# A change to a kernel

A Trainium2 kernel in raw Bass. Each change is traced through the code before it is run; then its result is given, and at the end why.

## The inputs

The reference program's inputs, by name, type and shape:

~~~text
x: float32 [64, 32, 128]
itok_B_0_7: int32 [64]
itok_B_6_14: int32 [64]
L0_cond_Wi: float32 [8, 128, 512]
L0_cond_bi: float32 [8, 512]
L0_cond_Wo: float32 [8, 512, 128]
L0_cond_bo: float32 [8, 128]
L0_cond_gamma: float32 [8, 128]
L0_cond_beta: float32 [8, 128]
L1_cond_ln_g: float32 [128]
L1_cond_ln_b: float32 [128]
L1_cond_subj_emb: float32 [32, 64]
L1_cond_hyp_w1: float32 [64, 128]
L1_cond_hyp_b1: float32 [128]
L1_cond_hyp_w2: float32 [128, 128]
L1_cond_hyp_b2: float32 [128]
L1_cond_sty_w1: float32 [128, 64]
L1_cond_sty_b1: float32 [64]
L1_cond_sty_w2: float32 [64, 256]
L1_cond_sty_b2: float32 [256]
L1_cond_router_w: float32 [128, 8]
L1_cond_exp_w1: float32 [8, 128, 512]
L1_cond_exp_b1: float32 [8, 512]
L1_cond_exp_w2: float32 [8, 512, 128]
L1_cond_exp_b2: float32 [8, 128]
~~~

## The kernel

This version passes the check below. Parts that the changes do not touch are left out, as marked.

~~~python
from contextlib import ExitStack
import concourse.bass as bass
from concourse import mybir
F32 = mybir.dt.float32
F32R = mybir.dt.float32r
I32 = mybir.dt.int32
ALU = mybir.AluOpType
ACT = mybir.ActivationFunctionType
AX = mybir.AxisListType
P = 128
class Chain:
    def __init__(self, engine, semaphore):
        self.engine, self.semaphore, self.count, self.extra = engine, semaphore, 0, 0
    def mark(self, instruction):
        self.count += 1
        instruction.then_inc(self.semaphore, 1)
    def link(self, instruction):
        self.mark(instruction)
        self.engine.wait_ge(self.semaphore, self.count + self.extra)
    def enter(self, i, per_turn):
        self.start, self.per_turn, self.extra = self.count, per_turn, i * per_turn
    def leave(self, turns):
        assert self.count - self.start == self.per_turn, (self.count - self.start, self.per_turn)
        self.count, self.extra = self.start + turns * self.per_turn, 0
def build(nc, x, expert_of, subject_of, Wi, bi, Wo, bo, gamma, beta, ln_g, ln_b, subj_emb, hyp_w1, hyp_b1,
          hyp_w2, hyp_b2, sty_w1, sty_b1, sty_w2, sty_b2, router_w, exp_w1, exp_b1, exp_w2, exp_b2, out):
    NS, S, D = x.shape
    E, _, FF = Wi.shape
    NU, SE = subj_emb.shape
    SH, SH2 = sty_w1.shape
    N = NS * S
    FT = FF // P
    TT = N // P
    SPT = P // S
    C = 512
    NB = N // C
    SB = C // S
    TB = C // P
    G = 8
    CW = G * S
    NW = (NS - E) // G + E
    assert D == P and NW % 2 == 1
    SLOTS = 4
    NP = N + CW
    x_rows = x.rearrange("s t d -> (s t) d")
    out_rows = out.rearrange("s t d -> (s t) d")
    gate_rows = nc.dram_tensor("gate_rows", [NB, E * C], F32, kind="Internal").ap()
    def col(v):
        return v.rearrange("(p o) -> p o", o=1)
    with ExitStack() as ctx:
        def sb(name, shape, dt=F32):
            return ctx.enter_context(nc.sbuf_tensor(name, shape, dt))
        def sem(name):
            return ctx.enter_context(nc.semaphore(name))
        bank = [ctx.enter_context(nc.psum_tensor(f"bank{i}", [P, 512], F32)) for i in range(8)]
        ident = sb("ident", [P, P])
# ... lines 57 to 59 left out
        total = sb("total", [P, C])
        part_of_quarter = total[0:NS, :].rearrange("p (q n) -> p q n", q=SPT)
        minus_half = sb("minus_half", [P, SB])
# ... lines 63 to 74 left out
        out_sb = below[:].rearrange("p e n -> p (e n)")[:, 0:C].rearrange("p (t d) -> p t d", d=D)
# ... lines 76 to 88 left out
        PACK, FIELD = 3, NS + 1
# ... lines 90 to 95 left out
        row_index = sb("row_index", [P, TT], I32)
# ... lines 97 to 134 left out
        OWN = 2
# ... lines 136 to 145 left out
        weighted = sb("weighted", [P, 2, C])
        hh, hl = xh, xl
        stats = [sb(f"stats{i}", [P, TB, 6]) for i in (1, 2)]
        moments = [sb(f"moments{i}", [P, TB, 2]) for i in (1, 2)]
        spread = [sb(f"spread{i}", [P, TB]) for i in (1, 2)]
        normal = [sb(f"normal{i}", [P, TB, D]) for i in (1, 2)]
        scratch = sb("scratch", [P, 1])
        carrier = sb("carrier", [P, 1])
        block_index = sb("block_index", [P, TB], I32)
        sums = sb("sums", [P, SB])
        rt = sb("rt", [P, SB])
        rmax = sb("rmax", [P, TB])
        rprob = sb("rprob", [P, TB, E])
        rs = sb("rs", [P, 4, TB, E])
# ... lines 160 to 162 left out
        gates = early[:, 0:E * C].rearrange("p (e c) -> p e c", e=E)
        names = """ids expert_id subject_id params params_gbb params_late consts consts2 idx_mm idx_ready perm_ready hot_ready table_ready starts_ready dve_own dve_first act_own pool_own
            small_mm small_out style_mm style_out x_turned x_high x_ready pads
            wi_high wo_high wi_low wi_low_pool wo_low wo_low_pool hid_mm gelu_done split_high split_low out_mm win_done
            v_high v_low res_turned var1_ready rstd1_ready normed1 back1 scaled1 y_ready y_turned var2_ready
            rstd2_ready normed2 back2 affine time_centred time_squared time_var res_fetched fetched  time_root x_read film_done h_high h_low
            logits_mm rmax_done exp_done comb_ready comb_mm comb_copied gates_stored bias_mm total_init
            up_mm relu_done relu_high relu_high_v relu_low down_mm weighted_done added out_turned out_copied
            index_copied stored"""
        s = {name: sem(name) for name in names.split()}
        gathered = [sem(f"gathered{j}") for j in range(NB)]
        wi_landed = [sem(f"wi_landed{i}") for i in range(SLOTS)]
        wo_landed = [sem(f"wo_landed{i}") for i in range(SLOTS)]
        gates_loaded = [sem("gates_loaded0"), sem("gates_loaded1")]
        block = ctx.enter_context(nc.Block())
        L = E * FT
        whole = lambda m: ((m + 1) * SB - E) // G + E
        norm1_bank = (6, 7, 3, 3)
        STEPS = 2 * NW
        LAG = 3
# ... lines 183 to 187 left out
        ACT_HIGHS, DVE_HIGHS = highs_by_act(L - 1), highs_by_dve(L - 1)
        up_bank = [bank[0], bank[1], bank[2]]
        down_bank = [bank[4], bank[5]]
        def in_landed(q):
            return wi_landed[q % SLOTS], 16 * (q // SLOTS + 1)
        def out_landed(q):
            return wo_landed[q % SLOTS], 16 * (q // SLOTS + 1)
        def load_words(engine):
            return [engine.value_load(start_table[0:1, i:i + 1], min_val=0, max_val=FIELD ** PACK - 1)
                    for i in range(NW // PACK)]
        def start_of(engine, words, k):
            return engine.snap(words[k // PACK] // FIELD ** (k % PACK) % FIELD * S, min_val=0, max_val=N)
        def low_of(k, which):
            names, pool_has = {"in": (("wi_low", "wi_low_pool"), in_on_pool), "out": (("wo_low", "wo_low_pool"), out_on_pool)}[which]
            return s[names[pool_has(k)]], sum(pool_has(j) == pool_has(k) for j in range(k + 1))
        @block.sync
        def _(sp):
            sp.dma_start(ids_all[:], expert_of.partition_broadcast(P)).then_inc(s["ids"], 16)
            sp.dma_start(ids_col[:, 1:2], col(subject_of)).then_inc(s["subject_id"], 16)
            for dst, src in ((b1_r[:], exp_b1), (sw1[:], sty_w1), (sw2[:], sty_w2), (cols[:, SG:SG + 1], col(sty_b2[0:D])),
                             (cols[:, SBT:SBT + 1], col(sty_b2[D:2 * D])), (b2_r[:], exp_b2), (rw[:], router_w),
                             (cols[:, LG:LG + 1], col(ln_g)), (cols[:, LB:LB + 1], col(ln_b))):
                sp.dma_start(dst, src).then_inc(s["params_late"], 16)
            sp.wait_ge(s["table_ready"], 1)
            def slot_free(sp, q):
                if q >= SLOTS and q - SLOTS < NW:
                    sp.wait_ge(s["wi_high"], q - SLOTS + 1)
                    sp.wait_ge(*low_of(q - SLOTS, "in"))
                    sp.wait_ge(s["wo_high"], q - SLOTS + 1)
                    sp.wait_ge(*low_of(q - SLOTS, "out"))
                elif q >= SLOTS:
                    sp.wait_ge(s["v_high"], q - SLOTS - NW + 1)
                    sp.wait_ge(s["v_low"], q - SLOTS - NW + 1)
            for k in range(NW):
                slot = k % SLOTS
                e = sp.value_load(expert_table[0:1, k:k + 1], min_val=0, max_val=E - 1)
                slot_free(sp, k)
                sp.dma_start(wraw[:, slot, 0:FF], Wi[bass.ds(e, 1), :, :].rearrange("o p f -> p (o f)"))\
                    .then_inc(wi_landed[slot], 16)
                sp.dma_start(wraw[:, slot, FF:2 * FF].rearrange("p (t d) -> p t d", t=FT),
                             Wo[bass.ds(e, 1), :, :].rearrange("o (t p) d -> p (o t) d", p=P))\
                    .then_inc(wo_landed[slot], 16)
            def load_v(e):
                slot = (NW + e) % SLOTS
                slot_free(sp, NW + e)
                sp.dma_start(wraw[:, slot, 0:FF], exp_w1[e]).then_inc(wi_landed[slot], 16)
                sp.dma_start(wraw[:, slot, FF:2 * FF].rearrange("p (t d) -> p t d", t=FT),
                             exp_w2[e].rearrange("(t p) d -> p t d", p=P)).then_inc(wo_landed[slot], 16)
            def gates_trip(b):
                sp.wait_ge(s["comb_copied"], b + 1)
                sp.dma_start(gate_rows[b:b + 1, :].rearrange("o (e c) -> (o e) c", e=E), comb_t[:])\
                    .then_inc(s["gates_stored"], 16)
                sp.wait_ge(s["gates_stored"], 16 * (b + 1))
                for half in range(2):
                    if b:
                        sp.wait_ge(s["weighted_done"], E * (b - 1) + E // 2 * (half + 1))
                    w = E * C // 2
                    sp.dma_start(gates[:, half * E // 2:(half + 1) * E // 2, :].rearrange("p e c -> p (e c)"),
                                 gate_rows[b, half * w:(half + 1) * w].partition_broadcast(P))\
                        .then_inc(gates_loaded[half], 16)
            for e in range(E - 2):
                load_v(e)
            gates_trip(0)
            for e in range(E - 2, E):
                load_v(e)
            for b in range(1, NB):
                gates_trip(b)
        @block.gpsimd
        def _(pool):
# ... lines 257 to 266 left out
            for q in range(SPT):
                own.link(nc.gpsimd.iota(part_of_quarter[:, q, q * S:(q + 1) * S], pattern=[[0, S]], base=0,
                                        channel_multiplier=S, allow_small_or_imprecise_dtypes=True))
                own.link(nc.gpsimd.iota(part_in_sample[q * S:(q + 1) * S, :], pattern=[[1, 1]], base=0,
                                        channel_multiplier=1, allow_small_or_imprecise_dtypes=True))
            nc.gpsimd.memset(scratch[:], 0.0).then_inc(s["consts2"], 1)
            nc.gpsimd.memset(minus_half[:], -0.5)
            nc.gpsimd.memset(zero_cols, 0.0).then_inc(s["consts2"], 1)
            for i, src in enumerate((gamma, beta, bo)):
                pool.dma_start(gbb_r[:, i, :], src).then_inc(s["params_gbb"], 16)
            def gather(j):
                for t in range(j * TB, (j + 1) * TB):
                    pool.indirect_dma_start(xg[:, t, :], None, x_rows,
                                            bass.IndirectOffsetOnAxis(row_index[:, t:t + 1], 0)).then_inc(gathered[j], 16)
            def low_in(k):
                pool.wait_ge(s["hid_mm"], 2 * k - 4)
                pool.wait_ge(*in_landed(k))
                pool.wait_ge(s["wi_high"], k + 1)
                nc.gpsimd.tensor_tensor(wil[:, k % 3, :], wraw[:, k % SLOTS, 0:FF], wih[:, k % 3, :], ALU.subtract)\
                    .then_inc(s["wi_low_pool"], 1)
            def low_out(k):
                if k >= 3:
                    pool.wait_ge(s["out_mm"], 2 * k - 4)
                pool.wait_ge(*out_landed(k))
                pool.wait_ge(s["wo_high"], k + 1)
                nc.gpsimd.tensor_tensor(wol[:, k % 3, :], wraw[:, k % SLOTS, FF:], woh[:, k % 3, :], ALU.subtract)\
                    .then_inc(s["wo_low_pool"], 1)
            def root(m, norm):
                pool.wait_ge(s[f"var{norm}_ready"], m + 1)
                v = spread[norm - 1][:]
                nc.gpsimd.tensor_tensor(v, v, minus_half[:, 0:TB], ALU.pow).then_inc(s[f"rstd{norm}_ready"], 1)
            def root_time(m):
                pool.wait_ge(s["time_var"], m + 1)
                nc.gpsimd.tensor_tensor(rt[:], rt[:], minus_half[:], ALU.pow).then_inc(s["time_root"], 1)
            samples = lambda v: v.rearrange("p (a n) -> p a n", n=S)
            each = lambda v: v.unsqueeze(2).to_broadcast([P, SB, S])
            def add_beta(m):
                pool.wait_ge(s["scaled1"], m + 1)
                nc.gpsimd.tensor_tensor(samples(res[:, m * C:(m + 1) * C]), samples(scaled[:]),
                                        each(per_sample[:, 1, m * SB:(m + 1) * SB]), ALU.add).then_inc(s["y_ready"], 1)
            pool.wait_ge(s["idx_ready"], 1)
            for j in range(NB):
                gather(j)
# ... lines 310 to 317 left out
            def low_v(e):
                pool.wait_ge(s["v_high"], e + 1)
                nc.gpsimd.tensor_tensor(vl[e], wraw[:, (NW + e) % SLOTS, :], vh[:, e, :], ALU.subtract)\
                    .then_inc(s["v_low"], 1)
            def low_tokens(m):
                pool.wait_ge(s["h_high"], m + 1)
                nc.gpsimd.tensor_tensor(hl[:, bass.ds(m * C, C)], hf[:], hh[:, bass.ds(m * C, C)], ALU.subtract)\
                    .then_inc(s["h_low"], 1)
            def add(b, e):
                pool.wait_ge(s["weighted_done"], E * b + e + 1)
                if e:
                    pool.wait_ge(s["added"], E * b + e)
                else:
                    pool.wait_ge(s["total_init"], b + 1)
                nc.gpsimd.tensor_tensor(total[:], total[:], weighted[:, e % 2, :], ALU.add).then_inc(s["added"], 1)
            def scatter(b):
                pool.wait_ge(s["out_copied"], b + 1)
                nc.gpsimd.tensor_copy(block_index[:], row_index[:, bass.ds(b * TB, TB)]).then_inc(s["index_copied"], 1)
                pool.wait_ge(s["index_copied"], b + 1)
                nc.gpsimd.tensor_tensor(scratch[:], scratch[:], scratch[:], ALU.add)
                for t in range(TB):
                    pool.indirect_dma_start(out_rows, bass.IndirectOffsetOnAxis(block_index[:, t:t + 1], 0),
                                            out_sb[:, t, :], None).then_inc(s["stored"], 16)
            def experts(b, first, last):
                if first:
                    low_v(2)
                    add_beta(2)
                    low_v(3)
                else:
                    add(b - 1, E - 2)
                    add(b - 1, E - 1)
                if not last:
                    root(b + 1, 2)
                if not first:
                    scatter(b - 1)
                for e in range(E - 2):
                    if first and e == 3:
                        low_v(6)
                    if e == 3 and not last:
                        low_tokens(b + 1)
                    add(b, e)
                    if first and e in (0, 1, 3):
                        low_v({0: 4, 1: 5, 3: 7}[e])
                    if e == 1 and not last:
                        root_time(b + 1)
                    if first and e == 1:
                        root(3, 1)
                    if first and e == 3:
                        add_beta(3)
            add_beta(0)
            root(0, 2)
            root(1, 1)
            low_v(0)
            root_time(0)
            root(2, 1)
            add_beta(1)
            low_tokens(0)
            low_v(1)
            experts(0, True, False)
            with pool.Fori(1, NB - 1) as b:
                experts(b, False, False)
            experts(NB - 1, False, True)
            add(NB - 1, E - 2)
            add(NB - 1, E - 1)
            scatter(NB - 1)
            pool.wait_ge(s["stored"], 16 * TT)
        @block.vector
        def _(dve):
            own = Chain(dve, s["dve_own"])
            V = nc.vector
            dve.wait_ge(s["consts"], 4)
# ... lines 389 to 396 left out
            own.link(V.tensor_reduce(place[:], smaller[:], AX.X, ALU.add))
            V.tensor_scalar(perm[:], iota_row[0:NS, :], place[:, 0:1], None, ALU.is_equal).then_inc(s["perm_ready"], 1)
            V.tensor_scalar(hot_expert[:], iota_row[0:NS, 0:E], idf_col[:, 0:1], None, ALU.is_equal)\
                .then_inc(s["perm_ready"], 1)
# ... lines 401 to 443 left out
            def x_block(j):
                dve.wait_ge(s["x_high"], j + 1)
                bk = bank[6 + j % 2]
                V.tensor_tensor(xl[:, j * C:(j + 1) * C], bk[:], xh[:, j * C:(j + 1) * C], ALU.subtract)\
                    .then_inc(s["x_ready"], 1)
                if j == 0:
                    dve.wait_ge(s["small_out"], 3)
                V.tensor_tensor(xb[:, j * C:(j + 1) * C].rearrange("p (a n) -> p a n", n=S),
                                bk[:].rearrange("p (a n) -> p a n", n=S),
                                per_sample[:, 2, j * SB:(j + 1) * SB].unsqueeze(2).to_broadcast([P, SB, S]),
                                ALU.add).then_inc(s["x_read"], 1)
            def low_in(k):
                if k >= 3:
                    dve.wait_ge(s["hid_mm"], 2 * k - 4)
                dve.wait_ge(*in_landed(k))
                dve.wait_ge(s["wi_high"], k + 1)
                V.tensor_tensor(wil[:, k % 3, :], wraw[:, k % SLOTS, 0:FF], wih[:, k % 3, :], ALU.subtract)\
                    .then_inc(s["wi_low"], 1)
            def low_out(k):
                dve.wait_ge(*out_landed(k))
                dve.wait_ge(s["wo_high"], k + 1)
                V.tensor_tensor(wol[:, k % 3, :], wraw[:, k % SLOTS, FF:], woh[:, k % 3, :], ALU.subtract)\
                    .then_inc(s["wo_low"], 1)
            def split(j):
                dve.wait_ge(s["gelu_done"], 2 * (j + 1))
                a, h, l = (v[:, j % 4, :] for v in (act_f, act_h, act_l))
                V.tensor_copy(h, a).then_inc(s["split_high"], 1)
                dve.wait_ge(s["split_high"], j + 1)
                V.tensor_tensor(l, a, h, ALU.subtract).then_inc(s["split_low"], 1)
            def finish(k):
                start = start_of(dve, words, k)
                if k:
                    dve.wait_ge(s["win_done"], k)
                dve.wait_ge(s["out_mm"], 2 * (k + 1))
                V.tensor_tensor(res[:, bass.ds(start, CW)], down_bank[k % 2][:, 0:CW], xb[:, bass.ds(start, CW)], ALU.add)\
                    .then_inc(s["win_done"], 1)
# ... lines 480 to 483 left out
            def norm_bank(m, norm):
                return bank[6 if norm == 2 else norm1_bank[m]]
            def moments_of(m, norm, own=own):
                dve.wait_ge(s["res_turned" if norm == 1 else "y_turned"], m + 1)
                for t in range(TB):
                    own.mark(V.bn_stats(stats[norm - 1][:, t, :], tiles(norm_bank(m, norm)[:])[:, t, :]))
                dve.wait_ge(own.semaphore, own.count + own.extra)
                V.tensor_copy(carrier[:], iota_part[:])
                for t in range(TB):
                    own.mark(V.bn_aggr(moments[norm - 1][:, t, :], stats[norm - 1][:, t, :]))
                dve.wait_ge(own.semaphore, own.count + own.extra)
                V.tensor_scalar(spread[norm - 1][:], moments[norm - 1][:, :, 1], {1: 1e-12, 2: 1e-5}[norm], None, ALU.add)\
                    .then_inc(s[f"var{norm}_ready"], 1)
            def normalise(m, norm):
                dve.wait_ge(s[f"rstd{norm}_ready"], m + 1)
                if not (isinstance(m, int) and m == 0):
                    dve.wait_ge(s[f"back{norm}"], m)
                for t in range(TB):
                    ins = V.tensor_scalar(normal[norm - 1][:, t, :], tiles(norm_bank(m, norm)[:])[:, t, :],
                                          moments[norm - 1][:, t, 0:1], spread[norm - 1][:, t:t + 1],
                                          ALU.subtract, ALU.mult)
                ins.then_inc(s[f"normed{norm}"], 1)
            def scale_gamma(m):
                dve.wait_ge(s["back1"], m + 1)
                if m:
                    dve.wait_ge(s["y_ready"], m)
                V.tensor_tensor(samples(scaled[:]), samples(norm_bank(m, 1)[:]),
                                each(per_sample[:, 0, m * SB:(m + 1) * SB]), ALU.mult).then_inc(s["scaled1"], 1)
            def centre_time(m):
                dve.wait_ge(s["affine"], m + 1)
                own.link(V.tensor_reduce(sums[:], samples(t0[:]), AX.X, ALU.add))
                V.scalar_tensor_tensor(samples(t1[:]), each(sums[:]), -1.0 / S, samples(t0[:]), ALU.mult, ALU.add)\
                    .then_inc(s["time_centred"], 1)
            def var_time(m):
                dve.wait_ge(s["time_squared"], m + 1)
                own.link(V.tensor_reduce(rt[:], samples(sq[:]), AX.X, ALU.add))
                V.tensor_scalar(rt[:], rt[:], 1.0 / S, 1e-8, ALU.mult, ALU.add).then_inc(s["time_var"], 1)
            def film(m):
                dve.wait_ge(s["time_root"], m + 1)
                own.link(V.tensor_tensor(rt[:], rt[:], film_a[:, bass.ds(m * SB, SB)], ALU.mult))
                own.link(V.tensor_tensor(samples(t1[:]), samples(t1[:]), each(rt[:]), ALU.mult))
                if not (isinstance(m, int) and m == 0):
                    dve.wait_ge(s["h_low"], m)
                V.tensor_tensor(samples(hf[:]), samples(t1[:]), each(film_b[:, bass.ds(m * SB, SB)]), ALU.add)\
                    .then_inc(s["film_done"], 1)
            def router_max(m):
                logits = bank[6][:, 0:TB * E].rearrange("p (t e) -> p t e", e=E)
                dve.wait_ge(s["logits_mm"], m + 1)
                own.link(V.tensor_reduce(rmax[:], logits, AX.X, ALU.max))
                V.tensor_tensor(rprob[:], logits, perx(rmax[:]), ALU.subtract).then_inc(s["rmax_done"], 1)
# ... lines 534 to 536 left out
            def choose(own, probs, largest, hot):
                own.link(V.tensor_tensor(hot, probs, perx(largest), ALU.is_equal))
                own.link(V.scalar_tensor_tensor(hot, hot, -float(E), iota_e, ALU.mult, ALU.add))
                own.link(V.tensor_reduce(number_p, hot, AX.X, ALU.min))
                own.link(V.tensor_tensor(hot, hot, perx(number_p), ALU.is_equal))
            def router_probs(m, own=own):
                dve.wait_ge(s["exp_done"], m + 1)
                own.link(V.tensor_reduce(total_p, rprob[:], AX.X, ALU.add))
                own.link(V.reciprocal(scale_p, total_p))
                own.link(V.tensor_tensor(rprob[:], rprob[:], perx(scale_p), ALU.mult))
                own.link(V.tensor_reduce(largest1, rprob[:], AX.X, ALU.max))
            def router_first(m, own=own):
                choose(own, rprob[:], largest1, hot1)
            def router_second(m, own=own):
                own.link(V.scalar_tensor_tensor(rest, hot1, -2.0, rprob[:], ALU.mult, ALU.add))
                own.link(V.tensor_reduce(largest2, rest, AX.X, ALU.max))
                choose(own, rest, largest2, hot2)
            def router_gates(m, own=own):
                own.mark(V.tensor_tensor(pair, largest1, largest2, ALU.add))
                own.link(V.tensor_tensor(both, hot1, hot2, ALU.add))
                own.mark(V.reciprocal(scale_p, pair))
                own.link(V.tensor_tensor(both, both, rprob[:], ALU.mult))
                V.tensor_tensor(comb[:], both, perx(scale_p), ALU.mult).then_inc(s["comb_ready"], 1)
            def copy_gates(m, first):
                dve.wait_ge(s["comb_mm"], m + 1)
                if not first:
                    dve.wait_ge(s["gates_stored"], 16 * m)
                    dve.wait_ge(s["bias_mm"], m)
                V.tensor_copy(comb_t[:], bank[7][0:E, :]).then_inc(s["comb_copied"], 1)
            def init_total(b, first):
                dve.wait_ge(s["bias_mm"], b + 1)
                if not first:
                    dve.wait_ge(s["out_turned"], b)
                V.tensor_tensor(total[:], bank[3][:], res[:, bass.ds(b * C, C)], ALU.add).then_inc(s["total_init"], 1)
            def low_hidden(b, n):
                m = n % 4
                dve.wait_ge(s["relu_done"], L * b + n + 1)
                if high_on_act(n):
                    dve.wait_ge(s["relu_high"], ACT_HIGHS * b + highs_by_act(n))
                else:
                    V.tensor_copy(act_h[:, m, :], act_f[:, m, :]).then_inc(s["relu_high_v"], 1)
                    dve.wait_ge(s["relu_high_v"], DVE_HIGHS * b + highs_by_dve(n))
                V.tensor_tensor(act_l[:, m, :], act_f[:, m, :], act_h[:, m, :], ALU.subtract).then_inc(s["relu_low"], 1)
            def weigh(b, e, fresh=False):
                dve.wait_ge(s["down_mm"], L * b + FT * (e + 1))
                dve.wait_ge(gates_loaded[2 * e // E], 16 * (b + 1))
                if not (fresh and e < 2):
                    dve.wait_ge(s["added"], E * b + e - 1)
                V.tensor_tensor(weighted[:, e % 2, :], down_bank[e % 2][:], gates[:, e, :], ALU.mult)\
                    .then_inc(s["weighted_done"], 1)
            own_first = Chain(dve, s["dve_first"])
            def experts(b, first, last):
                for n in range(L):
                    low_hidden(b, n)
                    if n >= 8 and n % FT == 0:
                        weigh(b, n // FT - 2, first)
                    if n in (0, 4) and not first:
                        weigh(b - 1, E - 2 + n // FT)
                    if n == 10:
                        init_total(b, first)
                    if first and n < 4:
                        (router_probs, router_first, router_second, router_gates)[n](b, own_first)
                    if n == (6 if first else 2):
                        copy_gates(b, first)
                    if first and n == 2:
                        scale_gamma(2)
                    if first:
                        if n == 14:
                            moments_of(NB - 1, 1, own_first)
                        if n == 18:
                            normalise(NB - 1, 1)
                        if n == 22:
                            scale_gamma(NB - 1)
                    if not last:
                        if n == 5:
                            moments_of(b + 1, 2)
                        if n == 7:
                            normalise(b + 1, 2)
                        if n == 13:
                            centre_time(b + 1)
                        if n == 16:
                            var_time(b + 1)
                        if n == 19:
                            film(b + 1)
                        if n == 23:
                            router_max(b + 1)
                        if n == 26:
                            router_probs(b + 1)
                        if n == 27:
                            router_first(b + 1)
                        if n == 29:
                            router_second(b + 1)
                        if n == 30:
                            router_gates(b + 1)
# ... lines 631 to 654 left out
                    normalise(0, 1)
                if j == 26:
                    scale_gamma(0)
            normalise(0, 2)
            finish(NW - 2)
            finish(NW - 1)
            moments_of(1, 1)
            dve.wait_ge(s["style_out"], 8)
            own.link(V.tensor_tensor(film_a[:], soft[:, 0, :], soft[:, 1, :], ALU.add))
            own.link(V.tensor_scalar(film_a[:], film_a[:], 1e-8, None, ALU.add))
            centre_time(0)
            normalise(1, 1)
            var_time(0)
            moments_of(2, 1)
            scale_gamma(1)
            film(0)
            normalise(2, 1)
            router_max(0)
            before = own.count
            experts(0, True, False)
            per = own.count - before
            with dve.Fori(1, NB - 1) as b:
                own.enter(b - 1, per)
                experts(b, False, False)
            own.leave(NB - 2)
            experts(NB - 1, False, True)
            weigh(NB - 1, E - 2)
            weigh(NB - 1, E - 1)
        @block.scalar
        def _(act):
            A = nc.scalar
            def layer(n, dst, src, func, bias):
                act.wait_ge(s["style_mm"], n + 1)
                A.activation(dst, src, func, bias=bias).then_inc(s["style_out"], 1)
# ... lines 689 to 693 left out
            def x_high(j):
                act.wait_ge(s["x_turned"], j + 1)
                A.copy(xh[:, j * C:(j + 1) * C], bank[6 + j % 2][:]).then_inc(s["x_high"], 1)
            def high_in(k):
                if k >= 3:
                    act.wait_ge(s["hid_mm"], 2 * k - 4)
                act.wait_ge(*in_landed(k))
                A.copy(wih[:, k % 3, :], wraw[:, k % SLOTS, 0:FF]).then_inc(s["wi_high"], 1)
            def high_out(k):
                if k >= 3:
                    act.wait_ge(s["out_mm"], 2 * k - 4)
                act.wait_ge(*out_landed(k))
                A.copy(woh[:, k % 3, :], wraw[:, k % SLOTS, FF:]).then_inc(s["wo_high"], 1)
            def gelu(j):
                k, half = divmod(j, 2)
                act.wait_ge(s["hid_mm"], j + 1)
                if j >= 4:
                    act.wait_ge(s["out_mm"], j - 3)
                for i in range(2):
                    A.activation(act_f[:, j % 4, i * CW:(i + 1) * CW], bank[j % 4][:, i * CW:(i + 1) * CW], ACT.Gelu,
                                 bias=bi_c[:, 2 * half + i, k:k + 1]).then_inc(s["gelu_done"], 1)
            act.wait_ge(s["small_mm"], 1)
            A.copy(sorted_expert[:], bank[1][0:E, 0:NS]).then_inc(s["small_out"], 1)
            A.copy(sorted_subject[:], bank[1][0:NU, NS:2 * NS]).then_inc(s["small_out"], 1)
            act.wait_ge(s["small_mm"], 2)
            A.copy(per_sample[:], bank[2][:, 0:3 * NS].rearrange("p (a n) -> p a n", a=3)).then_inc(s["small_out"], 1)
            act.wait_ge(s["small_mm"], 3)
            A.copy(bi_c[:], bank[3][:, 0:FT * NW].rearrange("p (a n) -> p a n", a=FT)).then_inc(s["small_out"], 1)
            A.copy(b1_c[:], bank[4][:, 0:FT * E].rearrange("p (a n) -> p a n", a=FT)).then_inc(s["small_out"], 1)
            act.wait_ge(s["small_out"], 5)
            def softplus():
                act.wait_ge(s["style_out"], 7)
                A.activation(soft[:, 2, :], soft[:, 2, :], ACT.Exp, scale=-1.0).then_inc(s["act_own"], 1)
                act.wait_ge(s["act_own"], 1)
                A.activation(soft[:, 1, :], soft[:, 2, :], ACT.Ln, bias=1.0).then_inc(s["style_out"], 1)
            def high_v(e):
                act.wait_ge(*in_landed(NW + e))
                act.wait_ge(*out_landed(NW + e))
                A.copy(vh[:, e, :], wraw[:, (NW + e) % SLOTS, :]).then_inc(s["v_high"], 1)
            def fetch_res(m):
                act.wait_ge(s["win_done"], whole(m))
                if m:
                    act.wait_ge(s["res_turned"], m)
                A.copy(fetched_res[:], res[:, m * C:(m + 1) * C]).then_inc(s["res_fetched"], 1)
            def fetch_y(m):
                act.wait_ge(s["y_ready"], m + 1)
                if not (isinstance(m, int) and m == 0):
                    act.wait_ge(s["y_turned"], m)
                A.copy(fetched_y[:], res[:, bass.ds(m * C, C)]).then_inc(s["fetched"], 1)
            def affine(m):
                act.wait_ge(s["back2"], m + 1)
                A.activation(t0[:], bank[6][:], ACT.Identity, bias=cols[:, LB:LB + 1], scale=cols[:, LG:LG + 1])\
                    .then_inc(s["affine"], 1)
            def square_time(m):
                act.wait_ge(s["time_centred"], m + 1)
                A.activation(sq[:], t1[:], ACT.Square).then_inc(s["time_squared"], 1)
            def high_tokens(m):
                act.wait_ge(s["film_done"], m + 1)
                A.copy(hh[:, bass.ds(m * C, C)], hf[:]).then_inc(s["h_high"], 1)
            def exp_router(m):
                act.wait_ge(s["rmax_done"], m + 1)
                A.activation(rprob[:], rprob[:], ACT.Exp).then_inc(s["exp_done"], 1)
            def copy_out(b, first):
                act.wait_ge(s["out_turned"], b + 1)
                if not first:
                    act.wait_ge(s["stored"], 16 * TB * b)
                A.copy(out_sb, bank[7][:].rearrange("p (t d) -> p t d", t=TB)).then_inc(s["out_copied"], 1)
            def relu(b, n, fresh):
                e, ft = divmod(n, FT)
# ... lines 763 to 771 left out
            def experts(b, first, last):
                for n in range(L):
                    relu(b, n, first)
                    if first and n % FT == 1 and n // FT + 2 < E:
                        high_v(n // FT + 2)
                    if n == 10 and not first:
                        copy_out(b - 1, isinstance(b, int) and b == 1)
                    if not last:
                        if n == 0:
                            fetch_y(b + 1)
                        if n == 11:
                            affine(b + 1)
                        if n == 15:
                            square_time(b + 1)
                        if n == 21:
                            high_tokens(b + 1)
                        if n == 25:
                            exp_router(b + 1)
                    if first and n == 10:
                        fetch_res(NB - 1)
            act.wait_ge(s["params"], 7 * 16)
            act.wait_ge(s["params_late"], 9 * 16)
            act.wait_ge(s["style_mm"], 1)
            A.copy(se_t[:], bank[7][0:SE, 0:NS]).then_inc(s["style_out"], 1)
            layer(1, hyp_t[:], bank[7][:, NS:2 * NS], ACT.Relu, cols[:, HB1:HB1 + 1])
            x_high(0)
# ... lines 798 to 821 left out
                if j == 21:
                    fetch_res(0)
                if j == 26:
                    fetch_res(1)
                if j == 28:
                    fetch_y(0)
            high_v(0)
            fetch_res(2)
            softplus()
            affine(0)
            square_time(0)
            high_v(1)
            high_tokens(0)
            exp_router(0)
            experts(0, True, False)
            with act.Fori(1, NB - 1) as b:
                experts(b, False, False)
            experts(NB - 1, False, True)
            copy_out(NB - 1, False)
        @block.tensor
        def _(pe):
            T = nc.tensor
            mm = T.matmul
            pe.wait_ge(s["consts2"], 1)
            pe.wait_ge(s["perm_ready"], 1)
            for q in range(SPT):
# ... lines 848 to 866 left out
            def style(n, lhs, rhs, rows):
                if n:
                    pe.wait_ge(s["style_out"], n)
                mm(bank[7][0:rows, n * NS:(n + 1) * NS], lhs, rhs, start=True, stop=True).then_inc(s["style_mm"], 1)
            def turn_x(j):
                pe.wait_ge(gathered[j], 16 * TB)
                if j >= 2:
                    pe.wait_ge(s["x_read"], j - 1)
                if j == 1:
                    pe.wait_ge(s["style_out"], 7)
                for t in range(TB):
                    last = T.transpose(bank[6 + j % 2][:, t * P:(t + 1) * P], xg[:, j * TB + t, :], ident[:])
                last.then_inc(s["x_turned"], 1)
# ... lines 880 to 923 left out
            def turn_res(m):
                pe.wait_ge(s["res_fetched"], m + 1)
                if m < 2:
                    pe.wait_ge(s["x_read"], m + 3)
                elif m == 2:
                    pe.wait_ge(s["gelu_done"], 2 * STEPS)
                else:
                    pe.wait_ge(s["total_init"], 1)
                for t in range(TB):
                    last = T.transpose(bank[norm1_bank[m]][:, t * P:(t + 1) * P], fetched_res[:, t * P:(t + 1) * P], ident[:])
                last.then_inc(s["res_turned"], 1)
            def turn_y(m):
                pe.wait_ge(s["fetched"], m + 1)
                if isinstance(m, int) and m == 0:
                    pe.wait_ge(s["scaled1"], 1)
                else:
                    pe.wait_ge(s["rmax_done"], m)
                for t in range(TB):
                    last = T.transpose(bank[6][:, t * P:(t + 1) * P], fetched_y[:, t * P:(t + 1) * P], ident[:])
                last.then_inc(s["y_turned"], 1)
            def turn_back(m, norm):
                dst = bank[6 if norm == 2 else norm1_bank[m]]
                pe.wait_ge(s[f"normed{norm}"], m + 1)
                for t in range(TB):
                    last = T.transpose(dst[:, t * P:(t + 1) * P], normal[norm - 1][:, t, :], ident[:])
                last.then_inc(s[f"back{norm}"], 1)
            def route(m):
                pe.wait_ge(s["film_done"], m + 1)
                for t in range(TB):
                    last = mm(bank[6][:, t * E:(t + 1) * E], hf[:, t * P:(t + 1) * P], rw[:], start=True, stop=True)
                last.then_inc(s["logits_mm"], 1)
            def turn_gates(m):
                pe.wait_ge(s["comb_ready"], m + 1)
                pe.wait_ge(s["scaled1"], 2)
                for t in range(TB):
                    last = T.transpose(bank[7][0:E, t * P:(t + 1) * P], comb[:, t, :], ident[:])
                last.then_inc(s["comb_mm"], 1)
            def bias_out(m, first):
                pe.wait_ge(s["comb_copied"], m + 1)
                if first:
                    pe.wait_ge(s["params_late"], 9 * 16)
                    pe.wait_ge(s["scaled1"], NB - 1)
                else:
                    pe.wait_ge(s["scaled1"], NB)
                    pe.wait_ge(s["total_init"], m)
                mm(bank[3][:], b2_r[:], comb_t[:], start=True, stop=True).then_inc(s["bias_mm"], 1)
            def up_v(b, n, fresh=False):
# ... lines 971 to 986 left out
                mm(up_bank[n % 3][:], h, tl, start=False, stop=False)
                mm(up_bank[n % 3][:], l, th, start=False, stop=True).then_inc(s["up_mm"], 1)
            def down_v(b, n, fresh):
                e, ft = divmod(n, FT)
                if ft == 0 and not (fresh and e < 2):
                    pe.wait_ge(s["weighted_done"], E * b + e - 1)
                if high_on_act(n):
                    pe.wait_ge(s["relu_high"], ACT_HIGHS * b + highs_by_act(n))
# ... lines 995 to 998 left out
                mm(dst, h, act_h[:, m, :], start=(ft == 0), stop=False)
                mm(dst, l, act_h[:, m, :], start=False, stop=False)
                pe.wait_ge(s["relu_low"], L * b + n + 1)
                mm(dst, h, act_l[:, m, :], start=False, stop=(ft == FT - 1)).then_inc(s["down_mm"], 1)
            def turn_total(b):
                pe.wait_ge(s["added"], E * (b + 1))
                if not (isinstance(b, int) and b == NB - 1):
                    pe.wait_ge(s["comb_copied"], b + 2)
                for t in range(TB):
                    last = T.transpose(bank[7][:, t * P:(t + 1) * P], total[:, t * P:(t + 1) * P], ident[:])
                last.then_inc(s["out_turned"], 1)
            def experts(b, first, last):
                for n in range(L):
                    if n + LAG < L:
                        up_v(b, n + LAG, first)
                    elif not last:
                        up_v(b + 1, n + LAG - L)
                    down_v(b, n, first)
                    if first and n == 3:
                        turn_gates(b)
                    if n == (5 if first else 3):
                        bias_out(b, first)
                    if n == 6 and not first:
                        turn_total(b - 1)
                    if not last:
                        if n == 1:
                            turn_y(b + 1)
                        if n == 8:
                            turn_back(b + 1, 2)
                        if n == 19:
                            route(b + 1)
                        if n == 30:
                            if not first:
                                pe.wait_ge(s["out_copied"], b)
                            turn_gates(b + 1)
                    if first:
                        if n == 0:
                            turn_back(2, 1)
                        if n == 10:
                            turn_res(NB - 1)
                        if n == 18:
                            turn_back(NB - 1, 1)
            pe.wait_ge(s["starts_ready"], 1)
            words = load_words(pe)
            style(0, emb[:], sorted_subject[:], SE)
            style(1, hw1[:], se_t[:], SH)
            turn_x(0)
# ... lines 1046 to 1075 left out
            for n in range(LAG):
                up_v(0, n, True)
            experts(0, True, False)
            with pe.Fori(1, NB - 1) as b:
                experts(b, False, False)
            experts(NB - 1, False, True)
            turn_total(NB - 1)
_INS = ['x', 'itok_B_0_7', 'itok_B_6_14', 'L0_cond_Wi', 'L0_cond_bi', 'L0_cond_Wo', 'L0_cond_bo', 'L0_cond_gamma',
        'L0_cond_beta', 'L1_cond_ln_g', 'L1_cond_ln_b', 'L1_cond_subj_emb', 'L1_cond_hyp_w1', 'L1_cond_hyp_b1',
        'L1_cond_hyp_w2', 'L1_cond_hyp_b2', 'L1_cond_sty_w1', 'L1_cond_sty_b1', 'L1_cond_sty_w2', 'L1_cond_sty_b2',
        'L1_cond_router_w', 'L1_cond_exp_w1', 'L1_cond_exp_b1', 'L1_cond_exp_w2', 'L1_cond_exp_b2']
def kernel(**inputs):
    import numpy as _np
# ... lines 1089 to 1093 left out
    for name in _INS:
        a = _np.ascontiguousarray(inputs[name])
        arrays[f"in_{name}_dram"] = a
        args.append(nc.dram_tensor(f"in_{name}_dram", a.shape, _mybir.dt.from_np(a.dtype), kind="ExternalInput").ap())
    args.append(nc.dram_tensor("out_0_dram", inputs["x"].shape, _mybir.dt.float32, kind="ExternalOutput").ap())
# ... lines 1099 to 1102 left out
~~~

## The check

Each version is built for the chip and then run in the instruction-level simulator with its race detector on. The run must end, and the outputs must be finite and agree with the reference within bounds. A version can fail by a data race, a semaphore race, a deadlock, NaN or inf, wrong values, a read of memory that it has not written, or a refusal by the build. The simulator fills memory that was never written with NaN and refuses most reads of bytes that still belong to an earlier tile.

## Change 1, to the kernel above

~~~diff
--- before.py
+++ after.py
@@ -150,6 +150,7 @@
         spread = [sb(f"spread{i}", [P, TB]) for i in (1, 2)]
         normal = [sb(f"normal{i}", [P, TB, D]) for i in (1, 2)]
         scratch = sb("scratch", [P, 1])
+        table_call = sb("table_call", [P, 1])
         carrier = sb("carrier", [P, 1])
         block_index = sb("block_index", [P, TB], I32)
         sums = sb("sums", [P, SB])
@@ -168,12 +169,14 @@
             rstd2_ready normed2 back2 affine time_centred time_squared time_var res_fetched fetched  time_root x_read film_done h_high h_low
             logits_mm rmax_done exp_done comb_ready comb_mm comb_copied gates_stored bias_mm total_init
             up_mm relu_done relu_high relu_high_v relu_low down_mm weighted_done added out_turned out_copied
-            index_copied stored"""
+            index_copied last_added last_turned last_copied stored"""
         s = {name: sem(name) for name in names.split()}
         gathered = [sem(f"gathered{j}") for j in range(NB)]
         wi_landed = [sem(f"wi_landed{i}") for i in range(SLOTS)]
         wo_landed = [sem(f"wo_landed{i}") for i in range(SLOTS)]
-        gates_loaded = [sem("gates_loaded0"), sem("gates_loaded1")]
+        PARTS = 4
+        PART = E // PARTS
+        gates_loaded = [sem(f"gates_loaded{i}") for i in range(PARTS)]
         block = ctx.enter_context(nc.Block())
         L = E * FT
         whole = lambda m: ((m + 1) * SB - E) // G + E
@@ -238,13 +241,13 @@
                 sp.dma_start(gate_rows[b:b + 1, :].rearrange("o (e c) -> (o e) c", e=E), comb_t[:])\
                     .then_inc(s["gates_stored"], 16)
                 sp.wait_ge(s["gates_stored"], 16 * (b + 1))
-                for half in range(2):
+                for part in range(PARTS):
                     if b:
-                        sp.wait_ge(s["weighted_done"], E * (b - 1) + E // 2 * (half + 1))
-                    w = E * C // 2
-                    sp.dma_start(gates[:, half * E // 2:(half + 1) * E // 2, :].rearrange("p e c -> p (e c)"),
-                                 gate_rows[b, half * w:(half + 1) * w].partition_broadcast(P))\
-                        .then_inc(gates_loaded[half], 16)
+                        sp.wait_ge(s["weighted_done"], E * (b - 1) + PART * (part + 1))
+                    w = PART * C
+                    sp.dma_start(gates[:, part * PART:(part + 1) * PART, :].rearrange("p e c -> p (e c)"),
+                                 gate_rows[b, part * w:(part + 1) * w].partition_broadcast(P))\
+                        .then_inc(gates_loaded[part], 16)
             for e in range(E - 2):
                 load_v(e)
             gates_trip(0)
@@ -331,9 +334,9 @@
                     pool.wait_ge(s["total_init"], b + 1)
                 nc.gpsimd.tensor_tensor(total[:], total[:], weighted[:, e % 2, :], ALU.add).then_inc(s["added"], 1)
             def scatter(b):
-                pool.wait_ge(s["out_copied"], b + 1)
                 nc.gpsimd.tensor_copy(block_index[:], row_index[:, bass.ds(b * TB, TB)]).then_inc(s["index_copied"], 1)
                 pool.wait_ge(s["index_copied"], b + 1)
+                pool.wait_ge(s["out_copied"], b + 1)
                 nc.gpsimd.tensor_tensor(scratch[:], scratch[:], scratch[:], ALU.add)
                 for t in range(TB):
                     pool.indirect_dma_start(out_rows, bass.IndirectOffsetOnAxis(block_index[:, t:t + 1], 0),
@@ -362,7 +365,7 @@
                         root_time(b + 1)
                     if first and e == 1:
                         root(3, 1)
-                    if first and e == 3:
+                    if first and e == 4:
                         add_beta(3)
             add_beta(0)
             root(0, 2)
@@ -370,16 +373,19 @@
             low_v(0)
             root_time(0)
             root(2, 1)
+            low_tokens(0)
             add_beta(1)
-            low_tokens(0)
             low_v(1)
             experts(0, True, False)
             with pool.Fori(1, NB - 1) as b:
                 experts(b, False, False)
             experts(NB - 1, False, True)
             add(NB - 1, E - 2)
-            add(NB - 1, E - 1)
-            scatter(NB - 1)
+            for half in range(2):
+                pool.wait_ge(s["last_copied"], half + 1)
+                for t in (TB // 2 * half, TB // 2 * half + 1):
+                    pool.indirect_dma_start(out_rows, bass.IndirectOffsetOnAxis(row_index[:, TT - TB + t:TT - TB + t + 1], 0),
+                                            out_sb[:, t, :], None).then_inc(s["stored"], 16)
             pool.wait_ge(s["stored"], 16 * TT)
         @block.vector
         def _(dve):
@@ -579,7 +585,7 @@
                 V.tensor_tensor(act_l[:, m, :], act_f[:, m, :], act_h[:, m, :], ALU.subtract).then_inc(s["relu_low"], 1)
             def weigh(b, e, fresh=False):
                 dve.wait_ge(s["down_mm"], L * b + FT * (e + 1))
-                dve.wait_ge(gates_loaded[2 * e // E], 16 * (b + 1))
+                dve.wait_ge(gates_loaded[e // PART], 16 * (b + 1))
                 if not (fresh and e < 2):
                     dve.wait_ge(s["added"], E * b + e - 1)
                 V.tensor_tensor(weighted[:, e % 2, :], down_bank[e % 2][:], gates[:, e, :], ALU.mult)\
@@ -596,16 +602,16 @@
                         init_total(b, first)
                     if first and n < 4:
                         (router_probs, router_first, router_second, router_gates)[n](b, own_first)
-                    if n == (6 if first else 2):
+                    if n == (5 if first else 2):
                         copy_gates(b, first)
                     if first and n == 2:
                         scale_gamma(2)
                     if first:
                         if n == 14:
                             moments_of(NB - 1, 1, own_first)
-                        if n == 18:
+                        if n == 21:
                             normalise(NB - 1, 1)
-                        if n == 22:
+                        if n == 25:
                             scale_gamma(NB - 1)
                     if not last:
                         if n == 5:
@@ -658,16 +664,16 @@
             normalise(0, 2)
             finish(NW - 2)
             finish(NW - 1)
-            moments_of(1, 1)
+            centre_time(0)
             dve.wait_ge(s["style_out"], 8)
             own.link(V.tensor_tensor(film_a[:], soft[:, 0, :], soft[:, 1, :], ALU.add))
             own.link(V.tensor_scalar(film_a[:], film_a[:], 1e-8, None, ALU.add))
-            centre_time(0)
+            moments_of(1, 1)
+            var_time(0)
             normalise(1, 1)
-            var_time(0)
             moments_of(2, 1)
+            film(0)
             scale_gamma(1)
-            film(0)
             normalise(2, 1)
             router_max(0)
             before = own.count
@@ -679,7 +685,15 @@
             own.leave(NB - 2)
             experts(NB - 1, False, True)
             weigh(NB - 1, E - 2)
-            weigh(NB - 1, E - 1)
+            dve.wait_ge(s["down_mm"], L * NB)
+            dve.wait_ge(gates_loaded[PARTS - 1], 16 * NB)
+            dve.wait_ge(s["added"], E * NB - 2)
+            for half in range(2):
+                c = slice(C // 2 * half, C // 2 * (half + 1))
+                own.link(V.tensor_tensor(weighted[:, 1, c], down_bank[1][:, c], gates[:, E - 1, c], ALU.mult))
+                if half == 0:
+                    dve.wait_ge(s["added"], E * NB - 1)
+                V.tensor_tensor(total[:, c], total[:, c], weighted[:, 1, c], ALU.add).then_inc(s["last_added"], 1)
         @block.scalar
         def _(act):
             A = nc.scalar
@@ -712,6 +726,8 @@
                 for i in range(2):
                     A.activation(act_f[:, j % 4, i * CW:(i + 1) * CW], bank[j % 4][:, i * CW:(i + 1) * CW], ACT.Gelu,
                                  bias=bi_c[:, 2 * half + i, k:k + 1]).then_inc(s["gelu_done"], 1)
+            act.wait_ge(s["consts2"], 2)
+            A.activation(table_call[:], minus_half[:, 0:1], ACT.Gelu)
             act.wait_ge(s["small_mm"], 1)
             A.copy(sorted_expert[:], bank[1][0:E, 0:NS]).then_inc(s["small_out"], 1)
             A.copy(sorted_subject[:], bank[1][0:NU, NS:2 * NS]).then_inc(s["small_out"], 1)
@@ -726,6 +742,7 @@
                 A.activation(soft[:, 2, :], soft[:, 2, :], ACT.Exp, scale=-1.0).then_inc(s["act_own"], 1)
                 act.wait_ge(s["act_own"], 1)
                 A.activation(soft[:, 1, :], soft[:, 2, :], ACT.Ln, bias=1.0).then_inc(s["style_out"], 1)
+                A.activation(table_call[:], minus_half[:, 0:1], ACT.Exp)
             def high_v(e):
                 act.wait_ge(*in_landed(NW + e))
                 act.wait_ge(*out_landed(NW + e))
@@ -825,10 +842,10 @@
                     fetch_res(1)
                 if j == 28:
                     fetch_y(0)
+            softplus()
+            fetch_res(2)
+            affine(0)
             high_v(0)
-            fetch_res(2)
-            softplus()
-            affine(0)
             square_time(0)
             high_v(1)
             high_tokens(0)
@@ -837,7 +854,12 @@
             with act.Fori(1, NB - 1) as b:
                 experts(b, False, False)
             experts(NB - 1, False, True)
-            copy_out(NB - 1, False)
+            act.wait_ge(s["stored"], 16 * TB * (NB - 1))
+            for half in range(2):
+                act.wait_ge(s["last_turned"], half + 1)
+                tiles = slice(TB // 2 * half, TB // 2 * (half + 1))
+                A.copy(out_sb[:, tiles, :], bank[7 - half][:, 0:C // 2].rearrange("p (t d) -> p t d", t=TB // 2))\
+                    .then_inc(s["last_copied"], 1)
         @block.tensor
         def _(pe):
             T = nc.tensor
@@ -1002,8 +1024,7 @@
                 mm(dst, h, act_l[:, m, :], start=False, stop=(ft == FT - 1)).then_inc(s["down_mm"], 1)
             def turn_total(b):
                 pe.wait_ge(s["added"], E * (b + 1))
-                if not (isinstance(b, int) and b == NB - 1):
-                    pe.wait_ge(s["comb_copied"], b + 2)
+                pe.wait_ge(s["comb_copied"], b + 2)
                 for t in range(TB):
                     last = T.transpose(bank[7][:, t * P:(t + 1) * P], total[:, t * P:(t + 1) * P], ident[:])
                 last.then_inc(s["out_turned"], 1)
@@ -1036,7 +1057,7 @@
                             turn_back(2, 1)
                         if n == 10:
                             turn_res(NB - 1)
-                        if n == 18:
+                        if n == 21:
                             turn_back(NB - 1, 1)
             pe.wait_ge(s["starts_ready"], 1)
             words = load_words(pe)
@@ -1079,7 +1100,13 @@
             with pe.Fori(1, NB - 1) as b:
                 experts(b, False, False)
             experts(NB - 1, False, True)
-            turn_total(NB - 1)
+            pe.wait_ge(s["out_copied"], NB - 1)
+            for half in range(2):
+                pe.wait_ge(s["last_added"], half + 1)
+                for i in range(TB // 2):
+                    t = TB // 2 * half + i
+                    last = T.transpose(bank[7 - half][:, i * P:(i + 1) * P], total[:, t * P:(t + 1) * P], ident[:])
+                last.then_inc(s["last_turned"], 1)
 _INS = ['x', 'itok_B_0_7', 'itok_B_6_14', 'L0_cond_Wi', 'L0_cond_bi', 'L0_cond_Wo', 'L0_cond_bo', 'L0_cond_gamma',
         'L0_cond_beta', 'L1_cond_ln_g', 'L1_cond_ln_b', 'L1_cond_subj_emb', 'L1_cond_hyp_w1', 'L1_cond_hyp_b1',
         'L1_cond_hyp_w2', 'L1_cond_hyp_b2', 'L1_cond_sty_w1', 'L1_cond_sty_b1', 'L1_cond_sty_w2', 'L1_cond_sty_b2',
~~~

### Trace

**Step 1. Hunks in order.**
- New SBUF `table_call` [P,1].
- New semaphores `last_added`, `last_turned`, `last_copied`. `gates_loaded` goes from 2 to `PARTS = 4`.
- `gates_trip`: four DMAs into `gates`, each waiting on `weighted_done`.
- `scatter`: the `block_index` copy moves ahead of the `out_copied` wait.
- Pool: `add_beta(3)` moves to e == 4; `low_tokens(0)` goes before `add_beta(1)`; the tail scatters in two halves from `row_index`.
- DVE: `weigh` index; `copy_gates(0)` at n = 5; `normalise(3,1)` at 21; `scale_gamma(3)` at 25; prologue reordered; last weigh and add done in halves.
- ACT: two table-warming activations, prologue reordered, last copy in halves from banks 7 and 6.
- PE: `turn_total` wait unconditional, `turn_back(3,1)` at 21, last transposes in halves.

**Step 2. Constants.** `norm1_bank` has four entries, so NB = 4, N = 2048. The n values reach 30 with E experts of FT tiles, which fits E = 8, FT = 4, L = 32. TB = 4, TT = 16. CW = 256 fits two halves in a bank, so S = 32, NS = 64, SB = 16, NW = 15, which is odd as asserted. `table_call` itself holds 4 bytes per partition.

**Step 3. Do the quarter gates cover and order correctly?** PART = 2 and w = 1024, so four parts make 4096 = E*C. For b = 1 the waits are `weighted_done` >= 2, 4, 6, 8; `weigh(0,6)` and `weigh(0,7)` run on DVE at n = 0 and 4 of block 1, before `weigh(1,0)` at n = 8 needs part 0. For b = 3 the last wait is 24, reached in block 3 at n = 4. `gates_loaded[e // PART]` picks 0,0,1,1,2,2,3,3. Each semaphore has one DMA in flight, because the next waits on weighs that waited for the previous one. Closed by `E * (b - 1) + PART * (part + 1)`.

**Step 4. Warm-up activations.** Who writes `minus_half` before ACT reads it? Pool issues the `scratch` memset (+1), `minus_half` memset, then the `zero_cols` memset (+1). ACT waits for 2. The Trainium skill's GPSIMD page says each core takes an instruction after finishing its share of the previous one, and completion needs all eight, so the `zero_cols` completion covers `minus_half`. `table_call` is never read, and ACT's wait for `small_out` 5, raised by its own copies, lies between the two writes. Both functions of -0.5 are finite.

**Step 5. DVE and ACT prologue: a cycle?** DVE: `finish(14)`, `centre_time(0)` needs `affine` 1. ACT: `softplus` (style_out 7), `fetch_res(2)` (`win_done` 13, `res_turned` 2), `affine(0)` (`back2` 1). `normalise(0,2)` precedes all this on DVE. Is PE's `turn_back(0,2)` held by something DVE now does later? In the passing order `normalise(1,1)` followed `centre_time(0)`, so PE already had `turn_back(0,2)` before `turn_back(1,1)`; outside DVE, `moments_of(1,1)` only feeds Pool's `root(1,1)`. Next, `moments_of(1,1)` releases `root(1,1)`, then `low_v(0)`, then `root_time(0)` after `var_time(0)`. ACT's `high_v(0)` before `square_time(0)` needs slot load 15, which needs window 11's splits, all earlier. `moments_of(2,1)` releases `root(2,1)`. `film(0)` needs `time_root` 1. No cycle.

**Step 6. Pool `low_tokens(0)` before `add_beta(1)`.** It needs `h_high` 1, from ACT after `film_done` 1. DVE reaches `film(0)` without `add_beta(1)`: `scale_gamma(1)` needs only `y_ready` 1. `scale_gamma(2)` needs `y_ready` 2, later at n = 2. It writes `hl`, which is `xl`; `film(0)` follows `finish(14)` on DVE, which waited for `out_mm` 30, so the windows' matmuls are over.

**Step 7. Aliases.** `time_centred` no longer implies that `film_a` was computed from `soft`. Whether `sq` or `t1` shares bytes with `soft` is in left-out lines, so nothing rests on it.

**Step 8. Block 0 shifts.** `copy_gates(0)` at DVE n = 5 needs `comb_mm` 1 from PE n = 3, which needs `relu_low` 4 and `comb_ready` 1, both from DVE n = 3. PE's `bias_out` at n = 5 follows. `normalise(3,1)` at 21 needs `rstd1_ready` 4: `root(3,1)` at Pool e = 1, after `root_time(1)` (DVE n = 16). PE at 21 needs `normed1` 4; DVE at 25 needs `back1` 4. Pool at e = 4 runs `add(0,4)` after `weighted_done` 5 (DVE n = 24), then waits for `scaled1` 4 (n = 25). `weigh(0,5)` at n = 28 needs `added` 4, already given. `fetch_y(3)` comes in block 2. Bodies of `up_v`, `down_v`, `relu` are partly left out; the printed waits show no cycle.

**Step 9. The tail.** `weighted_done` ends at 31; its largest waits are 30 in `down_v` and 31 in `add(3,6)`. DVE waits for `down_mm` 128, `gates_loaded[3]` 64, `added` 30, so `add(3,5)` has finished with `weighted[:, 1]`. It writes half 0, chained by `own.link`, waits for `added` 31 (`add(3,6)` left `total`), and adds. Half 1 is disjoint. `own.leave` restored a plain count, and the last block uses no `own`.
PE waits `out_copied` 3 (bank 7 read out), then `last_added` 1 and 2. Half 0 transposes columns 0 to 255 into bank 7, half 1 columns 256 to 511 into bank 6. Bank 6's last reader was DVE in block 2, before `last_added`. ACT reads bank 7 while PE may write bank 6: separate banks. DVE reads bank 5. ACT waits `stored` 192 before touching `out_sb`. Pool sends tiles 0,1 then 2,3; 12 + 4 = 16 transfers give 256 = 16*TT.

**Step 10. Names and waits removed.** Assigning `tiles` makes it local in the scalar function; no printed ACT line calls a helper of that name. `turn_total` is now called only for b <= 2, needing `comb_copied` up to 4, given at DVE n = 2 of block 3.

**Step 11. Does moving the copy in `scatter` lose an order?** `scatter(b)` rewrites `block_index`, which the four DMAs of `scatter(b - 1)` use as offsets. Formerly `out_copied` >= b+1 came first, and ACT's copy had waited for `stored` >= 64*b, so those transfers were complete. Now, at `scatter(1)` in block 2, Pool has passed `weighted_done` 16 (DVE n = 4) and `var2_ready` 4 (n = 5), reaching back to ACT n = 5. ACT's `stored` wait is at n = 10. So DMA completion is not ordered before the rewrite.
Is the index read part of the transfer or of its issue? The Trainium skill's DMA page says Q7 cores generate SWDGE descriptors and the SDMA engines consume them; it does not say exactly when offsets are read. If read while descriptors are made, Pool's many later adds lie between, including work by the same generating cores, and the rewrite is safe. If the detector holds the offset read open until `stored`, this is a race in the loop.
The data side stays ordered, since the `out_copied` wait still precedes the DMAs.

**Step 12. Weighing.** No deadlock, value fault or build refusal was found. The riskiest new access is the early write of `block_index` in `scatter`. It is closed if offsets are consumed at descriptor generation on Pool, with the intervening adds ordered behind it; otherwise a data race results. A pass is forecast with real doubt there.

Verdict before the run: it passes the check (chance of passing: 62 in 100).

### Result

The version failed with a data race.

~~~text
RaceCondition: Single-core race (core 0)
WRITE(block_index) without proper synchronization with prior op READ(block_index) that updates stored to 16, but this WRITE only waited on stored >= 0.
Prior Instruction I-678 :  PL DMACopy out=[dt.float32@out_0_dram_set:[[128, 2048], [1, 128]]] in=[dt.float32@below_set:[[576, 128], [1, 128]], dt.int32@block_index_set:[[4, 128], [1, 1]], R[Pool_last_index_676]] queue=qPoolDynamic mode=Copy oob_is_err=True cce_op=AluOpType.bypass single_packet=False ant_dge_precooked=False  update:S[stored]+=16
Current Instruction I-666 :  PL TensorCopy out=[dt.int32@block_index_set:[[4, 128], [1, 4]]] in=[dt.int32@row_index_set:R[Pool_tmp_671][[16, 128], [1, 4]]]  update:S[index_copied]++1
~~~

## Trying a fix

Step 11 found this: I-678 is an indirect DMA of `scatter(0)`, raising `stored` to 16; I-666, the next trip's `block_index` copy, had waited only for `stored` >= 0. A wait for 64*b before the copy supplies the order and keeps it ahead of `out_copied`.

~~~diff
--- before.py
+++ after.py
@@ -335,4 +335,5 @@
                 nc.gpsimd.tensor_tensor(total[:], total[:], weighted[:, e % 2, :], ALU.add).then_inc(s["added"], 1)
             def scatter(b):
+                pool.wait_ge(s["stored"], 16 * TB * b)
                 nc.gpsimd.tensor_copy(block_index[:], row_index[:, bass.ds(b * TB, TB)]).then_inc(s["index_copied"], 1)
                 pool.wait_ge(s["index_copied"], b + 1)
~~~

For `scatter(1)` and `scatter(2)` the wait asks for 64 and 128, exactly the increments of all earlier scatters, so no offset read is open at the rewrite. Those DMAs need nothing later from Pool, so no cycle arises, and later increments follow the wait. ACT already uses the same expression with a loop value. The remaining risk is a second fault in the halved tail, which the stopped run never reached; its printed waits look complete. Chance of passing: 88 in 100.

The patched version passed the check.

The run confirms that a wait for `stored` before the `block_index` copy satisfies the detector; the patched version was not run on a chip. The wait orders the rewrite behind the completion of all earlier scatters, so it cures the overlap. It gives up overlap of the copy with those transfers, but keeps the copy above the `out_copied` wait. The tail uses `row_index` and needs no such mend. The change's other hunks passed only together.

## Why change 1 failed

The rule that decides the case comes from the message: in this kernel, where no drain or barrier stands between the DMAs and the rewrite, a DMA's read of its offsets counts as open until its completion increment is waited for, directly or through another engine.

Before the change the `out_copied` wait gave that order through ACT, whose `copy_out` first waits for `act.wait_ge(s["stored"], 16 * TB * b)`. Harm on a chip is unclear: the Trainium skill's DMA page has the Q7 cores generate the descriptors, and eight `add` calls on Pool lie between the DMAs and the rewrite.

The trace in hindsight. Step 11 found the place and traced the lost order correctly. It even wrote "DMA completion is not ordered before the rewrite". The fault is in its weighing, carried into step 12: "A pass is forecast with real doubt there". That rested on two assumptions: that offsets are consumed at descriptor generation, and that the checker honours this. The check runs a race detector, `block_index` is an input of a DMA whose only completion sign is `.then_inc(s["stored"], 16)`, and no path from that semaphore reached the moved copy. That was enough to forecast a data race.

Step 6 also says `scale_gamma(1)` "needs only `y_ready` 1"; it waits for `back1` 2 as well. Its conclusion stands, since `film(0)` now precedes `scale_gamma(1)` on DVE.

To carry over. When a wait before a rewrite of memory that a DMA reads, its offsets included, is removed or moved below the rewrite, follow that wait through the other engine to the DMA's completion semaphore. If it was the only path to it, the rewrite is a compute instruction and only compute work lies between, expect a race report: that work on the issuing engine does not stand in for that path.
